# A change to a kernel

A Trainium2 kernel in raw Bass. Each change is traced through the code before it is run; then its result is given, and at the end why.

## The inputs

The reference program's inputs, by name, type and shape:

~~~text
x: float32 [16, 112, 512]
ctx_2048: float32 [16, 375, 512]
L0_attn_gamma: float32 [512]
L0_attn_beta: float32 [512]
L0_attn_W1: float32 [128, 512]
L0_attn_b1: float32 [128]
L0_attn_W2: float32 [64, 128]
L0_attn_b2: float32 [64]
L0_attn_W3: float32 [1, 64]
L0_attn_b3: float32 [1]
L0_attn_Wqkv: float32 [192, 512]
L0_attn_bqkv: float32 [192]
L0_attn_Wout: float32 [512, 64]
L0_attn_bout: float32 [512]
L0_xattn_Wq: float32 [512, 512]
L0_xattn_bq: float32 [512]
L0_xattn_Wkv: float32 [512, 1024]
L0_xattn_bkv: float32 [1024]
L0_xattn_Wp: float32 [512, 512]
L0_xattn_bp: float32 [512]
L0_ffn_w1: float32 [1408, 512]
L0_ffn_w2: float32 [1408, 512]
L0_ffn_w3: float32 [512, 1408]
~~~

## The kernel

This version passes the check below. Parts that the changes do not touch are left out, as marked.

~~~python
from contextlib import ExitStack
import numpy as np
import concourse.bass as bass
from concourse import mybir
ALU = mybir.AluOpType
ACT = mybir.ActivationFunctionType
F32 = mybir.dt.float32
BF16 = mybir.dt.bfloat16
FP16 = mybir.dt.float16
U16 = mybir.dt.uint16
X = mybir.AxisListType.X
ds = bass.ds
B, S, D = 16, 112, 512
ROWS = B * S
P = 128
RT = ROWS // P
DC = D // P
F1, F2 = 128, 64
SH, SD = 32, 2
SK = SH * SD
TOP = max(1, int(S * 0.1))
GI = 8
NG = S // GI
EPS = 1e-5
FLOOR = -3.0e38
CTX = 375
KEYS = B * CTX
H, HD = 16, 32
KT = 125
NKT = KEYS // KT
NEXP = 3
MAGIC = 1.5 * 2.0 ** 23
FFN = 1408
MC = FFN // P
class Chain:
    def __init__(self, eng, sem, base=0):
        self.eng, self.sem, self.base, self.n = eng, sem, base, 0
    def link(self, ins, carrier=None):
        self.n += 1
        ins.then_inc(self.sem, 1)
        self.eng.wait_ge(self.sem, self.base + self.n)
        if carrier is not None:
            self.eng.memset(carrier, 0.0)
def rstd_newton(dve, chain, rstd, var, tmp):
    chain.link(dve.tensor_tensor(tmp, var, rstd, ALU.mult))
    chain.link(dve.tensor_tensor(tmp, tmp, rstd, ALU.mult))
    chain.link(dve.tensor_scalar(tmp, tmp, -0.5, 1.5, ALU.mult, ALU.add))
    chain.link(dve.tensor_tensor(rstd, rstd, tmp, ALU.mult))
def sparse_attention(nc, a, aoT, ident, identb, ahead):
# ... lines 50 to 54 left out
    with ExitStack() as ctx:
        def sb(name, shape, dt=F32):
            return ctx.enter_context(nc.sbuf_tensor("p1_" + name, shape, dt))
        def pb(name, shape, dt=F32):
            return ctx.enter_context(nc.psum_tensor("p1_" + name, shape, dt))
        def sem(name):
            return ctx.enter_context(nc.semaphore("p1_" + name))
# ... lines 62 to 98 left out
        mx, den, rden = sb("mx", [S, SH]), sb("den", [S, SH]), sb("rden", [S, SH])
# ... lines 100 to 108 left out
        s_in, s_x = sem("s_in"), [sem(f"s_x{q}") for q in range(XQ)]
        s_w3z, s_w3g, s_aoz, s_stat, s_sqrt = sem("s_w3z"), sem("s_w3g"), sem("s_aoz"), sem("s_stat"), sem("s_sqrt")
        s_pc, s_prep, s_start = sem("s_pc"), sem("s_prep"), sem("s_start")
        s_xn, s_xT, s_xnT, s_hq, s_hb, s_hn, s_kvp = (sem(n) for n in ("s_xn", "s_xT", "s_xnT", "s_hq", "s_hb", "s_hn", "s_kvp"))
        s_pairv, s_paira, s_mm1, s_u, s_mm2 = (sem(n) for n in ("s_pairv", "s_paira", "s_mm1", "s_u", "s_mm2"))
        s_sims, s_sim, s_mask, s_mT, s_mTs, s_cum, s_oh = (sem(n) for n in ("s_sims", "s_sim", "s_mask", "s_mT", "s_mTs", "s_cum", "s_oh"))
        s_gk, s_sc, s_ex, s_gv, s_ao, s_aoT, s_aoTs = (sem(n) for n in ("s_gk", "s_sc", "s_ex", "s_gv", "s_ao", "s_aoT", "s_aoTs"))
        AHEAD = 2
        V, T, A = (4, 6, 8, 11, 13, 0, 13), (3, 5, 7, 10, 13, 0, 2), (9, 13, 1, 5)
        DV = 5
        loads = [
# ... lines 120 to 129 left out
            (ident[:], a["ident"]), (identb[:], a["identb"]), (tri[:], a["tri"]),
# ... lines 131 to 133 left out
        def schedule(eng_steps, pair_step, last=None):
# ... lines 135 to 139 left out
            if last:
                last()
# ... lines 142 to 173 left out
        def _(dve):
            dve.memset(w3[:], 0.0).then_inc(s_w3z, 1)
            dve.memset(w3g[:], 0.0).then_inc(s_w3z, 1)
            dve.sem_inc(s_mask, 1)
# ... lines 178 to 197 left out
            def normalise(b):
                if not isinstance(b, int) or b > 0:
                    dve.wait_ge(s_xT, b)
                dve.tensor_scalar(xn[:], xa[:, ds(b * D, D)], mean[:, ds(b, 1)], rstd[:, ds(b, 1)],
                                  ALU.subtract, ALU.mult).then_inc(s_xn, 1)
            def project(b, par):
                dve.wait_ge(s_hb, b + 1)
                c = Chain(dve, s_prep, PREPL * b)
                dve.tensor_scalar(hn[:, par, :], ps_hq[:, 0:S], -1.0, None, ALU.mult).then_inc(s_hn, 1)
# ... lines 207 to 213 left out
            def topk(b, c):
                dve.wait_ge(s_sim, 32 * (b + 1))
                c.link(dve.tensor_tensor(sim[:], simr[:], offdiag[:], ALU.mult), wait_col[:])
# ... lines 217 to 239 left out
            def mix(b, c):
# ... lines 241 to 250 left out
                dve.tensor_tensor(ao[:, 0:SK].rearrange("s (h e) -> s h e", e=SD), ao[:, 0:SK].rearrange("s (h e) -> s h e", e=SD),
                                  rden[:].unsqueeze(2).broadcast_to([S, SH, SD]), ALU.mult).then_inc(s_ao, 1)
# ... lines 253 to 288 left out
        def _(act):
# ... lines 290 to 292 left out
            def evac_x(b):
                act.wait_ge(s_xT, b + 1)
                for c in range(DC):
                    act.activation(xnT[:, c, :], ps_xT[:, c, 0:S], ACT.Identity, bias=beta[:, c:c + 1],
                                   scale=gamma[:, c:c + 1]).then_inc(s_xnT, 1)
            def evac_h(b, par):
                act.wait_ge(s_hq, b + 1)
                act.activation(hb[:, par, :], ps_hq[:, 0:S], ACT.Identity, bias=b1[:, 0:1]).then_inc(s_hb, 1)
            def evac_sim(b):
                act.wait_ge(s_mm2, NG * (b + 1))
                act.wait_ge(s_mask, b + 1)
                act.activation(sims[:], ps_sim[:, 0:GI // 2 * S], ACT.Identity, bias=b3[:, 0:1]).then_inc(s_sims, 1)
            def exps(b):
                act.wait_ge(s_sc, b + 1)
                act.activation(ex[:], sc[:], ACT.Exp, scale=float(1.0 / np.sqrt(SD))).then_inc(s_ex, 1)
            def evac_ao(b):
                act.wait_ge(s_aoT, b + 1)
                act.activation(aoT[:, ds(b * S, S)], ps_one[0:SK, 0:S], ACT.Copy).then_inc(s_aoTs, 1)
            def run(b, par, post, prep):
# ... lines 312 to 320 left out
                def pairs(g):
                    later(act, s_mm1, NG * b + g - RING + 1)
                    for r in range(DV, GI):
                        i = row(g, r)
                        ins = act.activation(pair[:, g % RING, r * S:(r + 1) * S], hn[:, par, :], ACT.Relu,
                                             bias=hb[:, par, i:i + 1])
                    ins.then_inc(s_paira, 1)
                def relus(g):
# ... lines 329 to 337 left out
                    act.activation(u[:, g % RING, :], ps_u[:, g % 2, 0:GI // 2 * S], ACT.Relu,
                                   bias=b2[:, 0:1]).then_inc(s_u, 1)
                schedule(steps, relus)
            act.sem_inc(s_aoTs, 1)
# ... lines 342 to 346 left out
        def _(pe):
# ... lines 348 to 374 left out
            def mask_back(b):
                pe.wait_ge(s_mask, b + 2)
                pe.wait_ge(s_aoTs, b + 1)
                pe.transpose(ps_one[:].bitcast(BF16)[0:S, 0:S], mask[:], identb[0:S, 0:S]).then_inc(s_mT, 1)
# ... lines 379 to 381 left out
            def gather(par, lo, signal):
                for t in range(TOP):
                    out = ps_g[:, t // NH1, (t % NH1) * SK:(t % NH1 + 1) * SK]
                    for part in range(3):
                        ins = pe.matmul(out, onehot[:, t, :], kvp[:, par, part, lo:lo + SK],
                                        start=(part == 0), stop=(part == 2))
# ... lines 388 to 395 left out
            def ao_back(b):
                pe.wait_ge(s_ao, b + 1)
                pe.transpose(ps_one[:, 0:S], ao[:], ident[0:S, 0:S]).then_inc(s_aoT, 1)
            def run(b, par, post, prep):
                steps = []
                if post:
                    steps += [(T[0], lambda: mask_back(b - 1)), (T[1], lambda: count(b - 1)),
                              (T[2], lambda: gather_k(b - 1, 1 - par)), (T[3], lambda: gather_v(b - 1, 1 - par)),
                              (T[4], lambda: ao_back(b - 1))]
                if prep:
                    steps += [(T[5], lambda: transpose_x(b + 1)), (T[6], lambda: hqkv(b + 1))]
# ... lines 407 to 425 left out
                schedule(steps, layer2, last=lambda: layer3_pair(NG - 2))
# ... lines 427 to 429 left out
def fetch(sp, inputs):
    for out, src in inputs[1]:
        sp.dma_start(out, src).then_inc(inputs[2], 16)
def row_of(vector, rows):
    return vector.rearrange("(o n) -> o n", o=1).broadcast_to([rows, vector.shape[0]])
def later(eng, sem, value):
    if not isinstance(value, int) or value > 0:
        eng.wait_ge(sem, value)
def layer_norm_rows(dve, c, y, stats, mv, mean, rstd, var, tmp, s_var, s_sqrt, sqrts):
# ... lines 439 to 442 left out
    dve.tensor_scalar(var[:], mv[:, :, 1], EPS, None, ALU.add).then_inc(s_var, 1)
# ... lines 444 to 447 left out
def query_inputs(nc, ctx, a):
    y, wout, wq, bout, bq = (ctx.enter_context(nc.sbuf_tensor("p2_" + n, shape, F32)) for n, shape in (
# ... lines 450 to 454 left out
    ], ctx.enter_context(nc.semaphore("p2_s_in"))
def project_queries(nc, a, inputs, aoT, sq, ident, identb, x1_dram, qT_dram):
    with ExitStack() as ctx:
        def sb(name, shape, dt=F32):
            return ctx.enter_context(nc.sbuf_tensor("p2_" + name, shape, dt))
        def pb(name, shape, dt=F32):
            return ctx.enter_context(nc.psum_tensor("p2_" + name, shape, dt))
        def sem(name):
            return ctx.enter_context(nc.semaphore("p2_" + name))
        (y, wout, wq, bout, bq), loads, s_in = inputs
# ... lines 465 to 470 left out
        qT = sb("qT", [P, DC, ROWS], BF16)
        ps_o, ps_t, ps_q = pb("ps_o", [P, 2, D]), pb("ps_t", [P, 2, DC, P]), pb("ps_q", [P, 2, D])
        ps_i = pb("ps_i", [P, 2, 2 * D], BF16)
        names = "o y var sqrt x1 c t tT q qi i qT st"
        s = {n: sem("s_" + n) for n in names.split()}
        LOADED = 16 * len(loads)
        SCALE = float(1.0 / np.sqrt(HD))
        block = ctx.enter_context(nc.Block())
        @block.sync
        def _(sp):
            sp.wait_ge(s["x1"], RT)
            sp.dma_start(x1_dram.rearrange("(t p) d -> p t d", p=P), y[:]).then_inc(s["st"], 16)
            sp.wait_ge(s["qT"], RT)
            sp.dma_start(qT_dram.rearrange("(c p) n -> p c n", p=P), qT[:]).then_inc(s["st"], 16)
            sp.wait_ge(s["st"], 32)
        @block.tensor
        def _(pe):
            pe.wait_ge(s_in, LOADED)
            for t in range(RT):
                later(pe, s["y"], t - 1)
                pe.matmul(ps_o[:, t % 2, :], aoT[:, t * P:(t + 1) * P], wout[:], start=True, stop=True)\
                    .then_inc(s["o"], 1)
            def queries(t):
                pe.wait_ge(s["tT"], t + 1)
                later(pe, s["q"], t - 1)
                for c in range(DC):
# ... lines 497 to 499 left out
            def turn(t):
                pe.wait_ge(s["qi"], t + 1)
                later(pe, s["qT"], t - 1)
                for c in range(DC):
                    ins = pe.transpose(ps_i[:, t % 2, c * P:(c + 1) * P], qi[:, t % 2, c * P:(c + 1) * P], identb[:])
                ins.then_inc(s["i"], 1)
            for t in range(RT + 2):
                if t < RT:
                    pe.wait_ge(s["x1"], t + 1)
                    later(pe, s["tT"], t - 1)
                    for c in range(DC):
                        ins = pe.transpose(ps_t[:, t % 2, c, :], y[:, t, c * P:(c + 1) * P], ident[:])
# ... lines 512 to 517 left out
        def _(act):
            act.wait_ge(s["var"], 1)
            act.activation(tmp[:], var[:], ACT.Sqrt).then_inc(s["sqrt"], 1)
            for t in range(RT + 2):
                if t < RT:
                    act.wait_ge(s["t"], t + 1)
                    later(act, s["c"], t - 1)
                    act.activation(yT[:, t % 2, :, :], ps_t[:, t % 2, :, :], ACT.Copy).then_inc(s["tT"], 1)
                if t >= 2:
                    u = t - 2
                    act.wait_ge(s["i"], u + 1)
                    act.activation(qT[:, :, u * P:(u + 1) * P], ps_i[:, u % 2, 0:D].rearrange("p (c n) -> p c n", c=DC),
                                   ACT.Copy).then_inc(s["qT"], 1)
        @block.vector
        def _(dve):
            c = Chain(dve, sem("s_chain"))
            dve.wait_ge(s_in, LOADED)
            for t in range(RT):
                dve.wait_ge(s["o"], t + 1)
                c.link(dve.scalar_tensor_tensor(y[:, t, :], y[:, t, :], 2.0, ps_o[:, t % 2, :], ALU.mult, ALU.add))
                dve.tensor_tensor(y[:, t, :], y[:, t, :], bout[:], ALU.add).then_inc(s["y"], 1)
# ... lines 539 to 542 left out
            for t in range(RT):
                dve.tensor_scalar(y[:, t, :], y[:, t, :], mean[:, t:t + 1], rstd[:, t:t + 1], ALU.subtract, ALU.mult)\
                   .then_inc(s["x1"], 1)
            for t in range(RT):
                dve.wait_ge(s["c"], t + 1)
                dve.tensor_tensor(qf[:].rearrange("p h d -> p (h d)"), ps_q[:, t % 2, :], bq[:], ALU.add)\
                   .then_inc(s["q"], 1)
                dve.wait_ge(s["q"], t + 1)
                c.link(dve.tensor_reduce(am[:], qf[:], X, ALU.max, apply_absolute_value=True))
                c.link(dve.tensor_scalar(sq[:, :, t], am[:], SCALE / 127.0, 1e-8, ALU.mult, ALU.max))
                c.link(dve.reciprocal(rq[:], sq[:, :, t]))
                c.link(dve.tensor_scalar(rq[:], rq[:], SCALE, None, ALU.mult))
                c.link(dve.tensor_tensor(qn[:], qf[:], rq[:].unsqueeze(2).broadcast_to([P, H, HD]), ALU.mult))
                later(dve, s["i"], t - 1)
                dve.tensor_scalar(qi[:, t % 2, :], qn[:].rearrange("p h d -> p (h d)"), MAGIC, MAGIC,
                                  ALU.add, ALU.subtract).then_inc(s["qi"], 1)
def key_inputs(nc, ctx, a):
    wkv, bk, bv = (ctx.enter_context(nc.sbuf_tensor("p3_" + n, shape, F32)) for n, shape in (
        ("wkv", [P, DC, 2 * D]), ("bk", [KT, D]), ("bv", [KT, D])))
    return (wkv, bk, bv), [
        (wkv[:], a["Wkv"].rearrange("(c p) n -> p c n", p=P)),
        (bk[:], row_of(a["bkv"][0:D], KT)), (bv[:], row_of(a["bkv"][D:2 * D], KT)),
    ], ctx.enter_context(nc.semaphore("p3_s_in"))
def project_keys(nc, a, inputs, svr, rv, identb, kT_dram, v_dram):
    with ExitStack() as ctx:
        def sb(name, shape, dt=F32):
            return ctx.enter_context(nc.sbuf_tensor("p3_" + name, shape, dt))
        def pb(name, shape, dt=F32):
            return ctx.enter_context(nc.psum_tensor("p3_" + name, shape, dt))
        def sem(name):
            return ctx.enter_context(nc.semaphore("p3_" + name))
        R = 4
        CH = 2 * KT
        (wkv, bk, bv), loads, s_in = inputs
        ctxT = sb("ctxT", [P, 2, DC, CH])
        kf, kn = sb("kf", [KT, H, HD]), sb("kn", [KT, H, HD])
        am, sk, rk = sb("am", [KT, H]), sb("sk", [KT, H]), sb("rk", [KT, H])
        kd = sb("kd", [KT, R, D])
        kd2 = sb("kd2", [KT, 2, D])
        kd3 = sb("kd3", [KT, 2, D])
        part = sb("part", [KT, R, 3, D], BF16)
        kTs = sb("kTs", [P, 2, DC * 3, CH], BF16)
        vf = sb("vf", [KT, R, D])
        vmax, vall = sb("vmax", [P, D]), sb("vall", [P, D])
        ps_k, ps_v = pb("ps_k", [KT, 2, D]), pb("ps_v", [KT, 2, D])
        ps_T = pb("ps_T", [P, 2, 16, P], BF16)
        s = {n: sem("s_" + n) for n in ("ctx k v kf vf kd h m l r2 r3 T ev kst chain vmax vmz vr chain2").split()}
        s_ctx = [s["ctx"], sem("s_ctx1")]
        s_kst = [s["kst"], sem("s_kst1")]
        s_vst = [sem(f"s_vst_{i}") for i in range(R)]
        LOADED = 16 * len(loads)
        NCH = NKT // 2
        ctxT_d = a["ctxT"].rearrange("(c p) n -> p c n", p=P)
        LAG = 3
        def steps(eng, step):
            for j in range(R):
                step(j, j)
            with eng.Fori(1, NKT // R) as k:
                for r in range(R):
                    step(k * R + r, r)
            for j in range(NKT, NKT + LAG):
                step(j, j % R)
        def first(j):
            return isinstance(j, int) and j < R
        def over(j):
            return isinstance(j, int) and j >= NKT
        def has(j, lag):
            return not (isinstance(j, int) and (j < lag or j - lag >= NKT))
        block = ctx.enter_context(nc.Block())
        @block.sync
        def _(sp):
            def load(ch, half):
                later(sp, s["v"], 2 * (ch - 1))
                sp.dma_start(ctxT[:, half, :, :], ctxT_d[:, :, ds(ch * CH, CH)]).then_inc(s_ctx[half], 16)
            def store_v(ch, half):
                for sub in range(2):
                    sp.wait_ge(s["vf"], 2 * ch + sub + 1)
                    sp.dma_start(v_dram[ds((2 * ch + sub) * KT, KT), :], vf[:, 2 * half + sub, :])\
                      .then_inc(s_vst[2 * half + sub], 16)
            def store_k(ch, half):
                sp.wait_ge(s["ev"], 2 * (ch + 1))
                dst = kT_dram.rearrange("a (c p) n -> p c a n", p=P)
                for c in range(DC):
                    sp.dma_start(dst[:, c, :, ds(ch * CH, CH)], kTs[:, half, c * 3:(c + 1) * 3, :])\
                      .then_inc(s_kst[half], 16)
            load(0, 0)
            load(1, 1)
            for ch in range(2):
                load(ch + 2, ch)
                store_v(ch, ch)
            with sp.Fori(1, NCH // 2 - 1) as k:
                for half in range(2):
                    load(2 * k + 2 + half, half)
                    store_v(2 * k + half, half)
                    store_k(2 * k - 2 + half, half)
            for half in range(2):
                store_v(NCH - 2 + half, half)
                store_k(NCH - 4 + half, half)
# ... lines 641 to 647 left out
        def _(pool):
            def step(j, r):
                if has(j, 0):
                    pool.wait_ge(s["h"], j + 1)
                    later(pool, s["m"], j - 1)
                    later(pool, s["r3"], j - 1)
                    pool.tensor_tensor(kd2[:, r % 2, :], kd[:, r, :], part[:, r, 0, :], ALU.subtract)\
                        .then_inc(s["r2"], 1)
                if has(j, 1):
                    pool.wait_ge(s["m"], j)
                    pool.wait_ge(s["r2"], j)
                    later(pool, s["l"], j - 2)
                    pool.tensor_tensor(kd3[:, (r - 1) % 2, :], kd2[:, (r - 1) % 2, :], part[:, (r - 1) % R, 1, :],
                                       ALU.subtract).then_inc(s["r3"], 1)
            steps(pool, step)
            pool.wait_ge(s["vmax"], NKT)
            pool.partition_all_reduce(vall[:], vmax[:], P, bass.bass_isa.ReduceOp.max).then_inc(s["vr"], 1)
        @block.tensor
        def _(pe):
            pe.wait_ge(s_in, LOADED)
            def step(j, r):
                if has(j, 0):
                    half, sub = r // 2, r % 2
                    pe.wait_ge(s_ctx[half], 16 * (j // R + 1) if isinstance(j, int) else 16 * (quotient[0] + 1))
                    for w, (ps, done, used) in enumerate(((ps_k, s["k"], s["kf"]), (ps_v, s["v"], s["vf"]))):
                        later(pe, used, j - 1)
                        for c in range(DC):
                            ins = pe.matmul(ps[:, r % 2, :], ctxT[:, half, c, sub * KT:(sub + 1) * KT],
                                            wkv[:, c, w * D:(w + 1) * D], start=(c == 0), stop=(c == DC - 1))
                        ins.then_inc(done, 1)
                if has(j, LAG):
                    o = (r - LAG) % R
                    pe.wait_ge(s["l"], j - LAG + 1)
                    later(pe, s["ev"], j - LAG)
                    for c in range(DC):
                        for n in range(3):
                            ins = pe.transpose(ps_T[:, (c * 3 + n) // 8, (c * 3 + n) % 8, 0:KT],
                                               part[:, o, n, c * P:(c + 1) * P], identb[0:KT, 0:KT])
                    ins.then_inc(s["T"], 1)
# ... lines 687 to 696 left out
        def _(act):
            def step(j, r):
                if has(j, 0):
                    act.wait_ge(s["kd"], j + 1)
                    later(act, s["T"], j - R + 1)
                    act.activation(part[:, r, 0, :], kd[:, r, :], ACT.Copy).then_inc(s["h"], 1)
                if has(j, 1):
                    act.wait_ge(s["r2"], j)
                    act.activation(part[:, (r - 1) % R, 1, :], kd2[:, (r - 1) % 2, :], ACT.Copy).then_inc(s["m"], 1)
                if has(j, 2):
                    act.wait_ge(s["r3"], j - 1)
                    act.activation(part[:, (r - 2) % R, 2, :], kd3[:, (r - 2) % 2, :], ACT.Copy).then_inc(s["l"], 1)
                if has(j, LAG):
                    o = (r - LAG) % R
                    act.wait_ge(s["T"], j - LAG + 1)
# ... lines 712 to 716 left out
                    for b, n in ((0, 8), (1, 4)):
                        ins = act.activation(kTs[:, o // 2, b * 8:b * 8 + n, (o % 2) * KT:(o % 2 + 1) * KT],
                                             ps_T[:, b, 0:n, 0:KT], ACT.Copy)
                    ins.then_inc(s["ev"], 1)
# ... lines 721 to 732 left out
        def _(dve):
            dve.memset(vmax[:], 0.0).then_inc(s["vmz"], 1)
            dve.wait_ge(s_in, LOADED)
            dve.wait_ge(s["vmz"], 1)
            LINKS = 6
            def tile(j, r):
                c = Chain(dve, s["chain"], LINKS * j)
                dve.wait_ge(s["k"], j + 1)
                dve.tensor_tensor(kf[:].rearrange("p h d -> p (h d)"), ps_k[:, r % 2, :], bk[:], ALU.add)\
                   .then_inc(s["kf"], 1)
# ... lines 743 to 745 left out
                dve.tensor_tensor(vf[:, r, :], ps_v[:, r % 2, :], bv[:], ALU.add).then_inc(s["vf"], 1)
                dve.wait_ge(s["kf"], j + 1)
                c.link(dve.tensor_reduce(am[:], kf[:], X, ALU.max, apply_absolute_value=True))
                c.link(dve.tensor_scalar(sk[:], am[:], 1.0 / 127.0, 1e-8, ALU.mult, ALU.max))
                c.link(dve.reciprocal(rk[:], sk[:]))
                c.link(dve.tensor_tensor(kn[:], kf[:], rk[:].unsqueeze(2).broadcast_to([KT, H, HD]), ALU.mult))
                dve.wait_ge(s["vf"], j + 1)
                c.link(dve.scalar_tensor_tensor(vmax[0:KT, :], vf[:, r, :], -1.0, vmax[0:KT, :], ALU.mult, ALU.max))
                c.link(dve.tensor_scalar(kn[:], kn[:], MAGIC, MAGIC, ALU.add, ALU.subtract))
                dve.tensor_tensor(vmax[0:KT, :], vmax[0:KT, :], vf[:, r, :], ALU.max).then_inc(s["vmax"], 1)
                if quotient[0] is not None:
                    dve.wait_ge(s["r2"], j - R + 1)
                dve.tensor_tensor(kd[:, r, :].rearrange("p (h d) -> p h d", h=H), kn[:],
                                  sk[:].unsqueeze(2).broadcast_to([KT, H, HD]), ALU.mult).then_inc(s["kd"], 1)
# ... lines 760 to 766 left out
            c = Chain(dve, s["chain2"])
            dve.wait_ge(s["vr"], 1)
            c.link(dve.tensor_scalar(svr[:], vall[:], 1.0 / 127.0, 1e-8, ALU.mult, ALU.max))
            c.link(dve.reciprocal(rv[:], svr[:]))
def cross_attention(nc, sq, svr, rv, xo, identb, ahead, qT_dram, kT_dram, v_dram):
    with ExitStack() as ctx:
        def sb(name, shape, dt=F32):
            return ctx.enter_context(nc.sbuf_tensor("p4_" + name, shape, dt))
        def pb(name, shape, dt=F32):
            return ctx.enter_context(nc.psum_tensor("p4_" + name, shape, dt))
        def sem(name):
            return ctx.enter_context(nc.semaphore("p4_" + name))
# ... lines 779 to 782 left out
        TB = NKT // NB
        EP = KEYS // NEXP
        LN255 = float(np.log(255.0))
        kT = sb("kT", [3 * HD, 2, KEYS], BF16)
        qs = sb("qs", [3 * HD, 2, ROWS], BF16)
        vh = sb("vh", [KT, 2, NKT * HD], BF16)
        vf = sb("vf", [KT, NKT * HD])
        nsq = sb("nsq", [P, H * RT])
        sc = sb("sc", [P, 2, KEYS])
        e = sb("e", [P, KEYS], U16)
        et = sb("et", [KT, NB, TB * P], BF16)
        top = sb("top", [P, 2, SG])
        mx, bias = sb("mx", [P, 2]), sb("bias", [P, 2])
        sums = sb("sums", [P, 2, RT * NEXP])
        den, rden = sb("den", [P, RT]), sb("rden", [P, RT])
        on = sb("on", [P, RT, HD])
        ps_s = pb("ps_s", [P, 2, 2, 512])
        ps_t = pb("ps_t", [KT, 2, TB * P], BF16)
        ps_o = pb("ps_o", [P, 2, 512])
        s = {n: sem("s_" + n) for n in "nsq qk copy top bias exp T evd eva pv chain norm vf vn vr free round".split()}
        s_kq = [sem("s_kq0"), sem("s_kq1")]
        ND = 6
        NORM = (0, 1, 3, 4)
        FEW = 4
        TURN, COPY = 3, 4
        block = ctx.enter_context(nc.Block())
        @block.sync
        def _(sp):
            def load(h, hp):
                if not isinstance(h, int) or h >= 2:
                    sp.wait_ge(s["qk"], SG * RT * (h - 1))
                for part in range(3):
                    sp.dma_start(kT[part * HD:(part + 1) * HD, hp, :], kT_dram[part, ds(h * HD, HD), :])\
                      .then_inc(s_kq[hp], 16)
                    sp.dma_start(qs[part * HD:(part + 1) * HD, hp, :], qT_dram[ds(h * HD, HD), :])\
                      .then_inc(s_kq[hp], 16)
                later(sp, s["vr"], h)
                sp.sem_inc(s["free"], 1)
                sp.dma_start(vf[:].rearrange("p (j d) -> p j d", d=HD), vd[:, :, ds(h * HD, HD)]).then_inc(s["vf"], 16)
            vd = v_dram.rearrange("(j p) d -> p j d", p=KT)
            load(0, 0)
            load(1, 1)
            fetch(sp, ahead)
            with sp.Fori(1, H // 2) as k:
                for hp in range(2):
                    load(2 * k + hp, hp)
        def is_first(n):
            return isinstance(n, int) and n == 0
        def heads(eng, first, step, finish):
            first()
            step(0, 0, 0, 0, 0)
            def head(k, hp, last):
# ... lines 835 to 838 left out
                step(base + RT - 1, RT - 1, 1, hp, k, last=last)
                if not last:
# ... lines 841 to 848 left out
        def _(pool):
            def values(h, hp):
                pool.wait_ge(s["vf"], 16 * (h + 1))
                pool.tensor_tensor(vf[:].rearrange("p (j d) -> p j d", d=HD), vf[:].rearrange("p (j d) -> p j d", d=HD),
                                   rv[0:KT, ds(h * HD, HD)].unsqueeze(1).broadcast_to([KT, NKT, HD]), ALU.mult)\
# ... lines 854 to 857 left out
                pool.sem_inc(s["round"], 1)
                pool.tensor_scalar(vh[:, hp, :], vf[:], MAGIC, MAGIC, ALU.add, ALU.subtract).then_inc(s["vr"], 1)
# ... lines 860 to 865 left out
        def _(pe):
            pe.sem_inc(s["pv"], NB)
            def products(n, g, t, hp, k):
                if g == 0 and isinstance(t, int) and t == 0:
                    pe.wait_ge(s_kq[hp], 16 * ND * (k + 1))
                later(pe, s["copy"], SG * n + g - 1)
                for b in range(2):
                    ins = pe.matmul(ps_s[:, g % 2, b, 0:MW], qs[:, hp, ds(t * P, P)],
                                    kT[:, hp, g * GW + b * MW:g * GW + (b + 1) * MW], start=True, stop=True)
                ins.then_inc(s["qk"], 1)
            def turn(n, i):
                pe.wait_ge(s["exp"], NEXP * n + i * NEXP // NB + 1)
                later(pe, s["evd"] if i % 2 == 0 else s["eva"], NB // 2 * n + i // 2)
                for j in range(TB):
                    at = (i * TB + j) * KT
                    ins = pe.transpose(ps_t[:, i % 2, j * P:(j + 1) * P], e[:, at:at + KT].bitcast(BF16), identb[:])
                ins.then_inc(s["T"], 1)
            def attend(n, i, t, hp, k):
                pe.wait_ge(s["evd"] if i % 2 == 0 else s["eva"], NB // 2 * n + i // 2 + 1)
                for j in range(TB):
                    ins = pe.matmul(ps_o[:, hp, ds(t * HD, HD)], et[:, i, j * P:(j + 1) * P],
# ... lines 887 to 889 left out
            def step(n, t, par, hp, k, last=False):
# ... lines 891 to 895 left out
                for g in range(SG):
                    if g == SG - 1 and isinstance(t, int) and t == 0:
                        pe.wait_ge(s["vr"], 2 * k + hp + 1)
                        later(pe, s["norm"], 2 * k + hp)
                    if not last:
# ... lines 901 to 913 left out
                n = H * RT - 1
                for g in range(NB):
                    attend(n, g, RT - 1, 1, H // 2 - 1)
                    if g % 2 == 1 and g <= TURN:
                        turn(n, g - TURN - 1 + NB)
                        if g < TURN:
                            turn(n, g - TURN + NB)
            heads(pe, first, step, finish)
        @block.scalar
        def _(act):
            act.preload_act_table(ACT.Exp)
            act.wait_ge(s["nsq"], 1)
            def evac(n, i):
                act.wait_ge(s["T"], NB * n + i + 1)
                act.wait_ge(s["pv"], NB * n + i + 1)
                act.activation(et[:, i, :], ps_t[:, i % 2, :].bitcast(U16), ACT.Copy).then_inc(s["eva"], 1)
            def step(n, t, par, hp, k, last=False):
                for part in range(NEXP):
                    if part == 0:
                        act.wait_ge(s["bias"], n + 1)
                        act.sem_inc(s["free"], 1)
                    act.activation(e[:, part * EP:(part + 1) * EP], sc[:, par, part * EP:(part + 1) * EP], ACT.Exp,
                                   bias=bias[:, par:par + 1], scale=sq[:].rearrange("p h t -> p (h t)")[:, ds(n, 1)],
                                   accum_out=sums[:, hp, ds(t * NEXP + part, 1)]).then_inc(s["exp"], 1)
                    if part == NEXP - 1:
                        evac(n, 1)
                    elif not is_first(n):
                        evac(n - 1, 2 * part + 3)
            def finish():
                evac(H * RT - 1, 3)
                evac(H * RT - 1, 5)
            heads(act, lambda: None, step, finish)
        @block.vector
        def _(dve):
            dve.tensor_scalar(nsq[:], sq[:].rearrange("p h t -> p (h t)"), -1.0, None, ALU.mult).then_inc(s["nsq"], 1)
            dve.wait_ge(s["nsq"], 1)
            def copies(n, g, par):
                if g == 0:
                    later(dve, s["exp"], NEXP * (n - 1))
                dve.wait_ge(s["qk"], SG * n + g + 1)
                dve.tensor_scalar(sc[:, par, g * GW:(g + 1) * GW].rearrange("p (b n) -> p b n", b=2),
                                  ps_s[:, g % 2, :, 0:MW], 1.0, None, ALU.mult, ALU.max,
                                  accum_out=top[:, par, g:g + 1]).then_inc(s["copy"], 1)
            def maxima(n, par):
                dve.wait_ge(s["copy"], SG * (n + 1))
                dve.tensor_reduce(mx[:, par:par + 1], top[:, par, :], X, ALU.max).then_inc(s["top"], 1)
            def biases(n, par):
                dve.wait_ge(s["top"], n + 1)
                dve.tensor_scalar(bias[:, par:par + 1], mx[:, par:par + 1], nsq[:, ds(n, 1)], LN255,
                                  ALU.mult, ALU.add).then_inc(s["bias"], 1)
            def evac(n, i):
                dve.wait_ge(s["T"], NB * n + i + 1)
                dve.wait_ge(s["pv"], NB * n + i + 1)
                dve.tensor_copy(et[:, i, :], ps_t[:, i % 2, :].bitcast(U16)).then_inc(s["evd"], 1)
            def normalise(h, hp, part):
                if part == 0:
                    dve.wait_ge(s["pv"], NB + NB * RT * (h + 1))
                else:
                    dve.wait_ge(s["chain"], 3 * h + part)
                if part == 0:
                    dve.tensor_reduce(den[:], sums[:, hp, :].rearrange("p (t n) -> p t n", n=NEXP), X, ALU.add)\
                       .then_inc(s["chain"], 1)
                elif part == 1:
                    dve.reciprocal(rden[:], den[:]).then_inc(s["chain"], 1)
                elif part == 2:
                    dve.tensor_tensor(on[:], ps_o[:, hp, 0:RT * HD].rearrange("p (t d) -> p t d", d=HD),
                                      rden[:].unsqueeze(2).broadcast_to([P, RT, HD]), ALU.mult).then_inc(s["chain"], 1)
                else:
                    dve.tensor_tensor(xo[:, :, ds(h * HD, HD)], on[:],
                                      svr[:, ds(h * HD, HD)].unsqueeze(1).broadcast_to([P, RT, HD]), ALU.mult)\
                       .then_inc(s["norm"], 1)
            def step(n, t, par, hp, k, last=False):
                for g in range(SG):
                    if g >= COPY and (g - COPY) % 2 == 0:
                        evac(n, g - COPY)
                    if 0 < g < COPY and (g - COPY) % 2 == 0 and not is_first(n):
                        evac(n - 1, g - COPY + NB)
                    if not last:
                        copies(n + 1, g, 1 - par)
                    if isinstance(t, int) and t == RT - 1 and not (isinstance(k, int) and 2 * k + hp == 0) and g in NORM:
                        normalise(2 * k + hp - 1, 1 - hp, NORM.index(g))
                if not last:
                    maxima(n + 1, 1 - par)
                evac(n, NB - COPY)
                if not last:
                    biases(n + 1, 1 - par)
            def first():
                for g in range(SG):
                    copies(0, g, 0)
                maxima(0, 0)
                biases(0, 0)
            def finish():
                evac(H * RT - 1, 4)
                for part in range(4):
                    normalise(H - 1, 1, part)
            dve.memset(den[:], 1.0).then_inc(s["norm"], 1)
            heads(dve, first, step, finish)
LOW = 2.0 ** -12
def weight_sources(a):
    return [a[n].rearrange("(c p) n -> p c n", p=P) for n in ("w1T", "w2T", "w3T")]
def projection_inputs(nc, ctx, a):
    wp, bp, raw0, raw1 = (ctx.enter_context(nc.sbuf_tensor("p5_" + n, shape, F32)) for n, shape in (
# ... lines 1016 to 1020 left out
    ], ctx.enter_context(nc.semaphore("p5_s_in"))
def output_projection(nc, a, inputs, ident, xo, y, t1, t2, t3, xh, xl, x1_dram):
    with ExitStack() as ctx:
        def sb(name, shape, dt=F32):
            return ctx.enter_context(nc.sbuf_tensor("p5_" + name, shape, dt))
        def pb(name, shape, dt=F32):
            return ctx.enter_context(nc.psum_tensor("p5_" + name, shape, dt))
        def sem(name):
            return ctx.enter_context(nc.semaphore("p5_" + name))
        (wp, bp, raw0, raw1), loads, s_in = inputs
# ... lines 1031 to 1039 left out
        s = {n: sem("s_" + n) for n in "raw x t tT o y var sqrt n xt xh xr xl mass total tern low chain".split()}
# ... lines 1041 to 1043 left out
        block = ctx.enter_context(nc.Block())
# ... lines 1045 to 1052 left out
        def _(pool):
            for i in range(3):
                pool.wait_ge(s["mass"], PC * (i + 1))
                at = slice(PC * i, PC * (i + 1))
                pool.partition_all_reduce(total[:, at], mass[:, at], P, bass.bass_isa.ReduceOp.add)\
                    .then_inc(s["total"], 1)
        @block.tensor
        def _(pe):
            pe.wait_ge(s_in, 16 * len(loads))
            for t in range(RT + 1):
                if t < RT:
                    later(pe, s["tT"], t - 1)
                    for c in range(DC):
                        ins = pe.transpose(ps_t[:, t % 2, c, :], xo[:, t, c * P:(c + 1) * P], ident[:])
                    ins.then_inc(s["t"], 1)
                if t >= 1:
                    u = t - 1
                    pe.wait_ge(s["tT"], u + 1)
                    later(pe, s["y"], u - 1)
# ... lines 1072 to 1075 left out
            for t in range(RT):
                pe.wait_ge(s["n"], t + 1)
                pe.wait_ge(s["tT"], RT)
                later(pe, s["xr"], t - 1)
                for c in range(DC):
                    ins = pe.transpose(ps_t[:, t % 2, c, :], y[:, t, c * P:(c + 1) * P], ident[:])
                ins.then_inc(s["xt"], 1)
        @block.scalar
        def _(act):
# ... lines 1085 to 1093 left out
            def low(i, piece):
                act.wait_ge(s["tern"], PC * i + piece + 1)
                t, at = (t1, t2, t3)[i], slice(PW * piece, PW * (piece + 1))
                act.activation(t[:, 1, at], t[:, 0, at], ACT.Copy, scale=LOW).then_inc(s["low"], 1)
            for piece in range(PC):
                weigh(0, piece)
            for t in range(RT):
                act.wait_ge(s["t"], t + 1)
                later(act, s["o"], t - 1)
# ... lines 1103 to 1122 left out
        def _(dve):
            c = Chain(dve, s["chain"])
            def ternary(i, piece):
# ... lines 1126 to 1131 left out
                hi, lo = (t1, t2, t3)[i][:, 0, at], (t1, t2, t3)[i][:, 1, at]
# ... lines 1133 to 1137 left out
            for t in range(RT):
                dve.wait_ge(s["o"], t + 1)
                c.link(dve.tensor_tensor(y[:, t, :], y[:, t, :], ps_o[:, t % 2, :], ALU.add))
                dve.tensor_tensor(y[:, t, :], y[:, t, :], bp[:], ALU.add).then_inc(s["y"], 1)
# ... lines 1142 to 1158 left out
def feed_forward(nc, room, y, t1, t2, t3, xh, xl, out):
# ... lines 1160 to 1162 left out
    with ExitStack() as ctx:
        def sb(name, shape, dt=F32):
            return ctx.enter_context(nc.sbuf_tensor("p6_" + name, shape, dt))
        def pb(name, shape, dt=F32):
            return ctx.enter_context(nc.psum_tensor("p6_" + name, shape, dt))
        def sem(name):
            return ctx.enter_context(nc.semaphore("p6_" + name))
# ... lines 1170 to 1175 left out
        s = {n: sem("s_" + n) for n in "u sig hid hh rest hl o y var sqrt n out chain".split()}
# ... lines 1177 to 1189 left out
        def _(pe):
            def up(c, m):
                n = MC * c + m
                later(pe, s["hid"], n - 1)
                for ps, w in ((ps_1, t1), (ps_2, t2)):
                    for q in range(2 * DC):
                        part, k = q // DC, q % DC
                        ins = pe.matmul(ps[:, m_par[0], 0:CR], w[:, part, k * FFN + m * P:k * FFN + (m + 1) * P],
                                        (xh, xl)[part][:, k, ds(c * CR, CR)], start=(q == 0), stop=(q == 2 * DC - 1))
                ins.then_inc(s["u"], 1)
                m_par[0] = 1 - m_par[0]
            def down(c, half):
                pe.wait_ge(s["hl"], MC * (c + 1))
                for u in range(CT):
                    pe.wait_ge(s["y"], CT * c + u + 1)
                    for m in range(MC):
                        for part in range(2):
                            ins = pe.matmul(ps_o[:, u, :], (hh, hl)[part][:, half, m, u * P:(u + 1) * P],
                                            t3[:, part, m * D:(m + 1) * D], start=(m + part == 0),
                                            stop=(m + part == MC))
# ... lines 1210 to 1222 left out
        def _(act):
            act.preload_act_table(ACT.Sigmoid)
            def chunk(c, half):
# ... lines 1226 to 1229 left out
                for m in range(MC):
                    n, par = MC * c + m, (m + half) % 2
                    act.wait_ge(s["u"], n + 1)
                    later(act, s["hid"], n - 1)
                    act.activation(sig[:, par, :], ps_1[:, par, 0:CR], ACT.Sigmoid).then_inc(s["sig"], 1)
                    tail(c, half, m)
            def tail(c, half, m):
# ... lines 1237 to 1241 left out
                if not (is_first(c) and m < 2):
                    at, hf = (m - 2, half) if m >= 2 else (MC - 2 + m, 1 - half)
                    act.wait_ge(s["rest"], n - 1)
                    act.activation(hl[:, hf, at, :], rest[:, par, :], ACT.Copy, scale=1.0 / LOW).then_inc(s["hl"], 1)
# ... lines 1246 to 1249 left out
        def _(dve):
            def hidden(c, half, m):
                n, par = MC * c + m, (m + half) % 2
                dve.wait_ge(s["sig"], n + 1)
                later(dve, s["rest"], n - 1)
                later(dve, s["hh"], n - 1)
                dve.tensor_tensor(hid[:, par, :], ps_2[:, par, 0:CR], sig[:, par, :], ALU.mult).then_inc(s["hid"], 1)
            def left(c, half, m):
# ... lines 1258 to 1260 left out
                later(dve, s["hl"], n - 2)
                dve.tensor_tensor(rest[:, 1 - par, :], hid[:, 1 - par, :], hh[:, hf, at, :], ALU.subtract)\
                   .then_inc(s["rest"], 1)
            def rows(c, u):
                t = CT * c + u
                dve.wait_ge(s["o"], t + 1)
                dve.tensor_tensor(yf[:, ds(t * D, D)], yf[:, ds(t * D, D)], ps_o[:, u, :], ALU.add).then_inc(s["y"], 1)
                dve.wait_ge(s["y"], CT + t + 1)
                dve.bn_stats(stats[:, ds(t * 6, 6)], yf[:, ds(t * D, D)]).then_inc(s["n"], 1)
# ... lines 1270 to 1281 left out
            dve.sem_inc(s["y"], CT)
            chunks(dve, chunk)
            dve.wait_ge(s["n"], RT)
            ch = Chain(dve, s["chain"])
            layer_norm_rows(dve, ch, y, stats[:].rearrange("p (t n) -> p t n", n=6), mv, mean, rstd, var, tmp,
                            s["var"], s["sqrt"], 1)
            for t in range(RT):
                dve.tensor_scalar(y[:, t, :], y[:, t, :], mean[:, t:t + 1], rstd[:, t:t + 1], ALU.subtract, ALU.mult)\
# ... lines 1290 to 1296 left out
def decoder(nc, a, out):
    x1_dram = nc.dram_tensor("x1_rows", (ROWS, D), F32, kind="Internal").ap()
    qT_dram = nc.dram_tensor("q_ints_T", (D, ROWS), BF16, kind="Internal").ap()
    kT_dram = nc.dram_tensor("k_parts_T", (3, D, KEYS), BF16, kind="Internal").ap()
    v_dram = nc.dram_tensor("v_rows", (KEYS, D), F32, kind="Internal").ap()
    with ExitStack() as ctx:
        def sb(name, shape, dt=F32):
            return ctx.enter_context(nc.sbuf_tensor(name, shape, dt))
        sq, svr, rv = sb("q_scales", [P, H, RT]), sb("v_scales", [P, D]), sb("v_scale_inverses", [P, D])
        ident, identb = sb("ident", [P, P]), sb("identb", [P, P], BF16)
        with ExitStack() as for_keys:
            of_keys = key_inputs(nc, for_keys, a)
            with ExitStack() as for_queries:
                of_queries = query_inputs(nc, for_queries, a)
                aoT = for_queries.enter_context(nc.sbuf_tensor("aoT", [SK, ROWS], F32))
                sparse_attention(nc, a, aoT, ident, identb, (of_queries, of_keys))
                project_queries(nc, a, of_queries, aoT, sq, ident, identb, x1_dram, qT_dram)
            project_keys(nc, a, of_keys, svr, rv, identb, kT_dram, v_dram)
        xo = sb("xo", [P, RT, D])
        of_projection = projection_inputs(nc, ctx, a)
        cross_attention(nc, sq, svr, rv, xo, identb, of_projection, qT_dram, kT_dram, v_dram)
        y = sb("y", [P, RT, D])
        t1, t2, t3 = (sb(n, [P, 2, DC * FFN], BF16) for n in ("t1", "t2", "t3"))
        xh = sb("xh", [P, DC, ROWS], FP16)
        xl = of_projection[0][3][:].bitcast(FP16)[:, 0:DC * ROWS].rearrange("p (c n) -> p c n", c=DC)
        output_projection(nc, a, of_projection, ident, xo, y, t1, t2, t3, xh, xl, x1_dram)
        feed_forward(nc, of_projection[0][2], y, t1, t2, t3, xh, xl, out)
def kernel(**inputs):
    import numpy as _np
# ... lines 1326 to 1331 left out
    i = {k: _np.asarray(v) for k, v in inputs.items()}
    at = _np.arange(S)
    arrays = {
        "x": lay(i["x"]), "ctxT": lay(i["ctx_2048"].reshape(KEYS, D).T),
        "W1T": lay(i["L0_attn_W1"].T), "WqkvT": lay(i["L0_attn_Wqkv"].T), "W2T": lay(i["L0_attn_W2"].T),
        "W3": lay(i["L0_attn_W3"]), "WoutT": lay(i["L0_attn_Wout"].T),
        "gamma": lay(i["L0_attn_gamma"].reshape(DC, P).T), "beta": lay(i["L0_attn_beta"].reshape(DC, P).T),
# ... lines 1339 to 1342 left out
        "w1T": lay(i["L0_ffn_w1"].T), "w2T": lay(i["L0_ffn_w2"].T), "w3T": lay(i["L0_ffn_w3"].T),
        "ident": _np.eye(P, dtype=_np.float32), "identb": _np.eye(P).astype(bf),
# ... lines 1345 to 1354 left out
~~~

## The check

Each version is built for the chip and then run in the instruction-level simulator with its race detector on. The run must end, and the outputs must be finite and agree with the reference within bounds. A version can fail by a data race, a semaphore race, a deadlock, NaN or inf, wrong values, a read of memory that it has not written, or a refusal by the build. The simulator fills memory that was never written with NaN and refuses most reads of bytes that still belong to an earlier tile. The race detector takes semaphore waits and drains, with what follows from them, as order. Queue order serves between TensorE's matmuls and transposes, except in the row-tile case below; on another engine it does not order a compute instruction's write after an earlier compute instruction's read, whatever the distance. It also counts as data races, when nothing orders them, two engines on one PSUM bank and 32-partition quadrant, reads included; two matmuls from different row tiles of one tiling mode into one bank and quadrant; and two Pool instructions in which different Q7 cores both read or both write the same 16 partitions, the cores being counted from each operand's start partition. A wait on an engine's compute instruction covers its earlier compute instructions. Most reads of SBUF or PSUM bytes last written under another tensor's name are refused, padding included.

## Change 1, to the kernel above

~~~diff
--- before.py
+++ after.py
@@ -28,7 +28,7 @@
 H, HD = 16, 32
 KT = 125
 NKT = KEYS // KT
-NEXP = 3
+NEXP = 2
 MAGIC = 1.5 * 2.0 ** 23
 FFN = 1408
 MC = FFN // P
@@ -792,7 +792,7 @@
         e = sb("e", [P, KEYS], U16)
         et = sb("et", [KT, NB, TB * P], BF16)
         top = sb("top", [P, 2, SG])
-        mx, bias = sb("mx", [P, 2]), sb("bias", [P, 2])
+        mx, bias, ln255 = sb("mx", [P, 2]), sb("bias", [P, 2]), sb("ln255", [P, 1])
         sums = sb("sums", [P, 2, RT * NEXP])
         den, rden = sb("den", [P, RT]), sb("rden", [P, RT])
         on = sb("on", [P, RT, HD])
@@ -922,14 +922,20 @@
         @block.scalar
         def _(act):
             act.preload_act_table(ACT.Exp)
-            act.wait_ge(s["nsq"], 1)
+            act.wait_ge(s["nsq"], 2)
             def evac(n, i):
                 act.wait_ge(s["T"], NB * n + i + 1)
                 act.wait_ge(s["pv"], NB * n + i + 1)
                 act.activation(et[:, i, :], ps_t[:, i % 2, :].bitcast(U16), ACT.Copy).then_inc(s["eva"], 1)
+            def bias_of(n, par):
+                act.wait_ge(s["top"], n + 1)
+                act.sem_inc(s["free"], 1)
+                act.activation(bias[:, par:par + 1], mx[:, par:par + 1], ACT.Identity, bias=ln255[:, 0:1],
+                               scale=nsq[:, ds(n, 1)]).then_inc(s["bias"], 1)
             def step(n, t, par, hp, k, last=False):
                 for part in range(NEXP):
                     if part == 0:
+                        bias_of(n, par)
                         act.wait_ge(s["bias"], n + 1)
                         act.sem_inc(s["free"], 1)
                     act.activation(e[:, part * EP:(part + 1) * EP], sc[:, par, part * EP:(part + 1) * EP], ACT.Exp,
@@ -938,7 +944,8 @@
                     if part == NEXP - 1:
                         evac(n, 1)
                     elif not is_first(n):
-                        evac(n - 1, 2 * part + 3)
+                        evac(n - 1, 3)
+                        evac(n - 1, 5)
             def finish():
                 evac(H * RT - 1, 3)
                 evac(H * RT - 1, 5)
@@ -946,7 +953,7 @@
         @block.vector
         def _(dve):
             dve.tensor_scalar(nsq[:], sq[:].rearrange("p h t -> p (h t)"), -1.0, None, ALU.mult).then_inc(s["nsq"], 1)
-            dve.wait_ge(s["nsq"], 1)
+            dve.memset(ln255[:], LN255).then_inc(s["nsq"], 1)
             def copies(n, g, par):
                 if g == 0:
                     later(dve, s["exp"], NEXP * (n - 1))
@@ -957,10 +964,6 @@
             def maxima(n, par):
                 dve.wait_ge(s["copy"], SG * (n + 1))
                 dve.tensor_reduce(mx[:, par:par + 1], top[:, par, :], X, ALU.max).then_inc(s["top"], 1)
-            def biases(n, par):
-                dve.wait_ge(s["top"], n + 1)
-                dve.tensor_scalar(bias[:, par:par + 1], mx[:, par:par + 1], nsq[:, ds(n, 1)], LN255,
-                                  ALU.mult, ALU.add).then_inc(s["bias"], 1)
             def evac(n, i):
                 dve.wait_ge(s["T"], NB * n + i + 1)
                 dve.wait_ge(s["pv"], NB * n + i + 1)
@@ -995,13 +998,10 @@
                 if not last:
                     maxima(n + 1, 1 - par)
                 evac(n, NB - COPY)
-                if not last:
-                    biases(n + 1, 1 - par)
             def first():
                 for g in range(SG):
                     copies(0, g, 0)
                 maxima(0, 0)
-                biases(0, 0)
             def finish():
                 evac(H * RT - 1, 4)
                 for part in range(4):
~~~

### Trace

1. The diff, hunk by hunk.
 - `NEXP` 3 → 2. This resizes `EP = KEYS // NEXP` from 2000 to 3000 and `sums` from 42 to 28 columns per half. It also touches the `exp` counts in `turn` and `copies`.
 - A new SBUF tensor `ln255` [P,1].
 - ACT waits `nsq` ≥ 2. A new `bias_of` waits on `top`, reads `mx`, `nsq` and `ln255`, writes `bias`, and increments `bias`. It runs before part 0.
 - In ACT `step`, `evac(n-1,3)` and `evac(n-1,5)` both follow part 0.
 - DVE swaps its `nsq` wait for a memset of `ln255`.
 - DVE `biases` is removed, both from the end of `step` (after `evac(n, NB - COPY)`) and from `first`.

2. Constants. NB, SG, GW and MW are set in left-out lines. TB*P bf16 per `ps_t` half, DVE evacs of even i up to 4 and ACT evacs of 1, 3 and 5 give NB = 6 and TB = 8, so each turn reads 1000 columns of `e`. NORM and COPY fit SG = 6 with groups of 1000 keys.

3. Do the `exp` thresholds still match the halves? `turn` waits `NEXP*n + i*NEXP//NB + 1`. For i = 0, 1, 2 that is 2n+1, and for i = 3, 4, 5 it is 2n+2. Turn 2 reads 2000..2999, inside part 0 (0..2999). Turn 3 reads 3000..3999, inside part 1. The reads after writes hold.

4. Is `ln255` written before it is read? `dve.memset(ln255[:], LN255).then_inc(s["nsq"], 1)` makes the count 2, and `act.wait_ge(s["nsq"], 2)` covers both DVE writes. Nothing on DVE reads `nsq` any longer, so the wait dropped there guarded only the removed code. Bias and scale as [128,1] pointer operands are legal for an ACTIVATE.

5. `mx[par]` reuse: `maxima(n)` overwrites what `bias_of(n-2)` read. `copies(n,0)` waits `exp` ≥ 2(n-1), which covers all exps of n-2 and the ACT instruction before them. `maxima(n)` waits on the copies. Ordered.

6. `bias[par]` reuse: `bias_of(n)` overwrites what the exps of n-2 read. Its `top` ≥ n+1 wait leads through `copy` to the same `exp` ≥ 2(n-1) wait. The read by part 0 has `act.wait_ge(s["bias"], n + 1)`. Ordered.

7. `sums`: column `t*2+part`, and the reduce uses `n=NEXP`, so shapes agree at 14 by 2. For head h, `normalise` part 0 runs on DVE in the last step of head h+1, before `maxima` of the next n. The `top` wait therefore covers it before head h+2 writes that half.

8. Can ACT deadlock with two evacs after part 0? In step n, ACT issues part 0, then waits T for turns (n-1,3) and (n-1,5). By the pattern in `finish`, turns 3 and 4 come at g = 1 and turn 5 at g = 3. Turn 5 needs `eva` for evac 3, which ACT does first. Products up to g = 3 need DVE copies of n+1, whose first wait is `exp` ≥ 2n, the exps of n-1, already issued. Of the Exp parts, turn (n,0) needs only part 0. `evac(n-1,5)` needs `pv` ≥ 6(n-1)+6, the attends of n-2. No cycle appears.

9. Writes after reads on `e`, before the change. Part 0 of n wrote 0..1999, read by turns (n-1,0) and (n-1,1); `evac(n-1,1)` waited T ≥ 6(n-1)+2. Part 1 wrote 2000..3999, and `evac(n-1,3)` had waited T ≥ 6(n-1)+4. Part 2 wrote 4000..5999 after `evac(n-1,5)`, T ≥ 6(n-1)+6.

10. The same after the change. Part 1 of n writes 3000..5999, read by turns 3, 4 and 5. `evac(n-1,5)` now stands before it with T ≥ 6(n-1)+6, so it is covered. Part 0 writes 0..2999, read by turns 0, 1 and 2 of n-1. The last ACT wait on T before it is in `evac(n-1,1)`, T ≥ 6(n-1)+2. Does anything cover turn (n-1,2), whose increment makes T 6(n-1)+3?

11. Candidate one is the bias path. Formerly `evac(n-1,2)` on DVE waited T ≥ 6(n-1)+3 and `biases(n)` followed it, so ACT's wait on `bias` depended on a DVE instruction issued after that wait. Now `bias` comes from ACT itself, and its `top` comes from `maxima(n + 1, 1 - par)`, which stands before `evac(n, NB - COPY)`. For n = 1, `top` ≥ 2 is raised before DVE waits T ≥ 3. This path no longer covers turn (0,2).

12. Candidate two is `qk`. `top(n)` depends on all copies of n, hence on `products(n,5)`, and a wait on a TensorE instruction covers earlier ones. If turn (n-1,2) were issued before `products(n,5)`, it would be covered. The deciding lines (901 to 913) are left out. `finish` does turns 3 and 4 at g = 1 and turn 5 at g = 3, each after `attend`. With TURN = 3 the same formulas put turn 0 at g = 3 and turns 1 and 2 at g = 5. In `step` the printed `if not last:` stands right after the `vr` wait, at the place where products would be issued, ahead of the attends and turns. That makes turn (n-1,2) the last thing in the PE step, after `products(n,5)`. On this reading `qk` does not cover it.

13. Candidate three is `pv` in `evac(n-1,1)`: ≥ 6(n-1)+2 is met by attends of n-2, earlier than turn (n-1,2). No cover. `copies(n,0)` waits on older `exp` counts. No cover there either.

14. First trip, n = 1: ACT finishes `evac(0,1)` (T ≥ 2), gets `top` ≥ 2, computes the bias and writes `e[:, 0:3000]`. PE turn (0,2) reads `e[:, 2000:3000]` by eight transposes, and T = 3 would show them done. Nothing printed orders ACT's write after that read. Timing usually lets turn 2 finish first, since `evac(0,1)` is long, so values would likely be right; the detector counts order, not time.

15. Weighing: deadlock, semaphores, shapes and initialisation all close. The certain loss is the order that `evac(n-1,2)` before `biases(n)` gave, while part 0 grew over the 1000 columns that turn 2 reads. The remaining doubt is the unprinted PE order at g = 5. The forecast is a data race on `e[:, 2000:3000]` between the Exp of part 0 and the transposes of turn 2, first at n = 1.

Verdict before the run: it fails with a data race (chance of passing: 17 in 100).

### Result

The version failed with a data race.

~~~text
RaceCondition: Single-core race (core 0)
WRITE(p4_e) without proper synchronization with prior op READ(p4_e) which is PE instruction #3151, but this WRITE is only synchronized with PE instructions through #3150.
Prior Instruction I-4198 :  PE Matmult wait:S[p4_s_evd]>=1 out=[dt.bfloat16@p4_ps_t_set:[[2048, 125], [1, 128]]] in=[dt.bfloat16@identb_set:[[128, 128], [1, 128]], dt.bfloat16@p4_e_set+2000:[[6000, 128], [1, 125]]] start_tensor_calc=True stop_tensor_calc=True is_transpose=True tile_size=(128, 128) tile_position=(0, 0) 
Current Instruction I-8302 : ACT Activation out=[dt.uint16@p4_e_set:[[6000, 128], [1, 3000]], dt.float32@p4_sums_set:R[Activation_tmp_8300][[56, 128], [1, 1]]] in=[dt.float32@p4_sc_set+6000:[[12000, 128], [1, 3000]], dt.float32@p4_bias_set+1:[[2, 128], [1, 1]], dt.float32@q_scales_set:R[Activation_tmp_8294][[224, 128], [1, 1]], 0] func=ActivationFunctionType.Exp  update:S[p4_s_exp]++1
~~~

## Trying a fix

Steps 10 to 14 found it: PE #3151 is turn (0,2)'s first transpose, reading `p4_e` from column 2000; ACT I-8302, part 0 of n = 1, is covered only through #3150. ACT must wait `T` ≥ `NB * (n - 1) + 3` before part 0.

~~~diff
--- before.py
+++ after.py
@@ -937,4 +937,5 @@
                     if part == 0:
                         bias_of(n, par)
+                        later(act, s["T"], NB * (n - 1) + 3)
                         act.wait_ge(s["bias"], n + 1)
                         act.sem_inc(s["free"], 1)
~~~

The added wait counts turn (n-1,2), the last reader of columns 0 to 2999, and `later` skips it at n = 0. Turn 2 needs part 0 of n-1 and the DVE evac of turn 0, neither of which needs part 0 of n; the old bias path carried the same order, so a deadlock is unlikely. The remaining risks are the left-out PE schedule, one more register expression and a second race that this one hid. Chance of passing: 87 in 100.

The patched version passed the check.

The run confirms that ACT's wait on `T` closes the race and brings no deadlock; the patched version was not run on a chip. It cures the fault: `NEXP = 2` and the bias on ACT stay. What it gives up is part 0 of n starting before turn (n-1,2) is done. By the code, `evac(n, NB - COPY)` placed before `maxima(n + 1, 1 - par)` would carry the same order through `top`; that was not run.

## Why change 1 failed

The rule comes from the check: ACT needs a wait chain that covers the PE read before it overwrites those columns. Before the change part 0 stopped at column 1999, and turn 2's columns belonged to part 1, which stood behind `evac(n-1,3)`.

On a chip, the overview page of the Trainium skill calls unsynchronised access by independent engines a real hazard. By the ScalarE rates, though, `evac(0, 1)` over 1024 columns takes about a microsecond, and the Exp reaches column 2000 well over a microsecond later. Harm is possible but unshown; not run.

The trace in hindsight. Steps 10 and 11 decided it, and they hold: part 0 grew over turn 2's columns while the `top` path skipped `evac(n, NB - COPY)`.

Step 12 rested on left-out PE lines, taking the order from `finish`. The first result settles that doubt: the first read of turn 2 is not covered by any path, `qk` included. Step 8's finding of no cycle also stands with the added wait, since the patched version ran to its end. Step 14's remark that timing would likely keep values right stays not run.

To carry over. When a write is re-split into larger parts and a small producer moves to the consumer's own engine, list for each part every reader of its columns. Then find the waits that cover all of them, including waits that were only inherited through the moved producer.
